# A change to a kernel

A Trainium2 kernel in raw Bass. Each change is traced through the code before it is run; then its result is given, and at the end why.

## The inputs

From the reference program:

~~~python
kernel_name = 'mk_gnn_preln_d2_gnn_r8_59b4fa'
~~~

The reference program's inputs, by name, type and shape:

~~~text
x: float32 [6250, 128]
src: int32 [106250]
dst: int32 [106250]
edge_type_16: int32 [106250]
L0_gnn_W1: float32 [128, 128]
L0_gnn_b1: float32 [128]
L0_gnn_W2: float32 [128, 128]
L0_gnn_b2: float32 [128]
L1_gnn_edge_emb_W: float32 [16, 32]
L1_gnn_msg_W: float32 [128, 160]
L1_gnn_msg_b: float32 [128]
L1_gnn_upd_W: float32 [128, 128]
L1_gnn_upd_b: float32 [128]
L1_gnn_ln_g: float32 [128]
L1_gnn_ln_b: float32 [128]
~~~

## The kernel

This version passes the check below. Parts that the changes do not touch are left out, as marked.

~~~python
import concourse.bass as bass
from concourse import mybir
from contextlib import ExitStack
P = 128
C = 8
GE = C * P
GROUPS_STEP = 4
STEPS_MAIN = 13
BLOCK_C = GROUPS_STEP * C
GROUPS = 2 * STEPS_MAIN * GROUPS_STEP
def gnn_program(nc, N, x, src, dst, first_dst, etype_cols, etype, W1T, b1, W2T, b2, embT, msgWT, msg_b,
                updWT, upd_b, ln_g, ln_b, out):
# ... lines 13 to 19 left out
    F = x.shape[1]
    TILES = x.shape[0] // P
# ... lines 22 to 24 left out
    LAYERS = 3
# ... lines 26 to 29 left out
    WINDOWS = TILES + 1
    COLS = WINDOWS * P + P
    UNITS = []
    while sum(map(len, UNITS)) < BUCKETS:
        at = sum(map(len, UNITS))
        UNITS.append(range(at, at + (7 if len(UNITS) < 4 else 6)))
    U, J = len(UNITS), 7
    R = 13
    assert sum(map(len, UNITS)) == BUCKETS == 4 * R and U % 2 == 0
    assert N + WIN_G <= COLS and N - 1 + WIN_B <= COLS
    HALVES = ((0, 4), (4, 3))
    STEP = 7
    STEPS = TILES // STEP
# ... lines 43 to 45 left out
    with ctx:
        def sb(name, shape, dt=fp32):
            return ctx.enter_context(nc.sbuf_tensor(name, shape, dt))
        def sem(name):
            return ctx.enter_context(nc.semaphore(name))
        def sems(name, n):
            return [sem(f"{name}{k}") for k in range(n)]
        tab = [nc.dram_tensor(f"table{k}", (TILES * P, F if k == 2 else K3 * F), fp32 if k == 2 else bf16,
                              kind="Internal").ap() for k in range(LAYERS)]
# ... lines 55 to 61 stand in the diff
        dst_all = sb("dst_all", [P, GROUPS * C], i32)
        base_all = sb("base_all", [P, GROUPS], i32)
        rel = sb("rel", [P, GROUPS * C])
# ... lines 65 to 111 left out
        agg = sb("agg", [P, COLS])
        x_or_cnt = sb("x_or_cnt", [P, COLS])
        cnt = x_or_cnt[:, :]
        xres = x_or_cnt[:, 0:TILES * F].rearrange("p (t f) -> p t f", f=F)
        htab = sb("htab", [P, TILES, K3 * F], bf16)
        stats = sb("stats", [P, TILES, 6])
# ... lines 118 to 123 stand in the diff
            n = 1
            for d in shape[1:]:
                n *= d
            a = region[0:shape[0], at // 4:(at + n * size + 3) // 4]
# ... lines 128 to 130 left out
            return a, at + (n * size + 3) // 4 * 4
        def carver(region):
            at = [0]
# ... lines 134 to 145 left out
        mean_T = [take([P, n * P]) for _, n in HALVES]
        hslot = [take([P, n, F]) for _, n in HALVES]
        rslot = [take([P, n, F]) for _, n in HALVES]
        oslot = [take([P, n, F]) for _, n in HALVES]
        has_in = [take([1, n * P]) for _, n in HALVES]
        rinv = [take([P, n * P]) for _, n in HALVES]
# ... lines 152 to 185 left out
        edges_in = sem("edges_in")
        x_in = sem("x_in")
        weights_in = sem("weights_in")
        consts = sem("consts")
        cleared = sem("cleared")
        dve_step = sem("dve_step")
        far_ready = sem("far_ready")
        far_known = sem("far_known")
        setup_done = sem("setup_done")
        type_rows_ready = sem("type_rows_ready")
        idx_ready = sems("idx_ready", 4)
        gathered = sems("gathered", 4)
        hot_ready = sems("hot_ready", 4)
        summed = sems("summed", 4)
        types_loaded = sems("types_loaded", 4)
        types_hot_ready = sems("types_hot_ready", 4)
        types_done = sems("types_done", 4)
        pre_ready = sems("pre_ready", 4)
        msgs_ready = sems("msgs_ready", 4)
        added = sems("added", 5)
        counted = sems("counted", 5)
        src_loaded = sems("src_loaded", U)
        src_hot_ready = sem("src_hot_ready")
        dst_hot_ready = sem("dst_hot_ready")
        unit_picked = sem("unit_picked")
        unit_summed = sem("unit_summed")
        pick_done = sems("pick_done", R)
        pick_read = sems("pick_read", R)
        messages_ready = sem("messages_ready")
        in_tile_ready = sem("in_tile_ready")
        before_done = sem("before_done")
        coded_ready = sem("coded_ready")
        table_done = sem("table_done")
        code_f_ready = sem("code_f_ready")
        code_T_done = sem("code_T_done")
        code_T_ready = sem("code_T_ready")
        code_T_stored = sem("code_T_stored")
        fb_idx = sem("fb_idx")
        fb_gathered = sem("fb_gathered")
        fb_types_in = sem("fb_types_in")
        fb_types_hot = sem("fb_types_hot")
        fb_types_done = sem("fb_types_done")
        fb_pre = sem("fb_pre")
        fb_msgs = sem("fb_msgs")
# ... lines 230 to 237 stand in the diff
        post_read = sems("post_read", 2)
        stats_ready = sem("stats_ready")
        std_ready = sem("std_ready")
        norm_ready = sem("norm_ready")
        h_ready = sems("h_ready", 2)
        rest_h = sems("rest_h", 2)
        second_h = sems("second_h", 2)
        parts_ready = sems("parts_ready", 2)
        tr_done = sems("tr_done", 2)
        tr_read = sems("tr_read", 2)
        y_done = sems("y_done", 2)
        z_ready = sems("z_ready", 2)
        scaled = sems("scaled", 2)
        out_ready = sems("out_ready", 2)
        stored = sems("stored", 2)
        out_stored = sems("out_stored", 2)
# ... lines 254 to 256 left out
        FB_ALL = GROUPS * WINDOWS
        block = ctx.enter_context(nc.Block())
        def loop(eng, n, step, peel=False):
            if peel:
                step(0, True)
            with eng.Fori(1 if peel else 0, n) as i:
                step(i, False)
        class Steps:
            def __init__(self, eng):
                self.eng, self.base, self.n = eng, 0, 0
            def done(self, ins):
                ins.then_inc(dve_step, 1)
                self.n += 1
            def wait(self):
                self.eng.wait_ge(dve_step, self.base + self.n)
            def loop(self, n, per, step, peel=False):
                start = self.base + self.n
                def one(i, first):
                    self.base, self.n = i * per + start, 0
                    step(i, first)
                    assert self.n == per, self.n
                loop(self.eng, n, one, peel)
                self.base, self.n = start + n * per, 0
        class Count:
# ... lines 281 to 300 left out
            def before(self, times=1):
                return self(times, 0)
        def tiles(i, h):
            t0, n = HALVES[h]
            return bass.ds(i * STEP + t0, n)
        def nodes(i, h):
            t0, n = HALVES[h]
            return bass.ds(i * (STEP * P) + t0 * P, n * P)
        part = lambda k: slice(k * F, (k + 1) * F)
# ... lines 310 to 314 left out
        def _(sp):
# ... lines 316 to 320 left out
            sp.dma_start(xres, x_v).then_inc(x_in, 16)
# ... lines 322 to 325 left out
            for k, b in enumerate((b1, b2, msg_b, upd_b)):
# ... lines 327 to 329 left out
            def store_codes(b, n):
                sp.wait_ge(code_T_ready, n)
                for k, to in enumerate((src_tab, type_tab)):
                    sp.dma_start(to[bass.ds(b, 1), :, :].rearrange("a t s -> (a t) s"), code_T[:, k * P:(k + 1) * P])\
# ... lines 334 to 369 stand in the diff
                        if layer == 0:
                            sp.wait_ge(code_T_stored, c(32, 32))
                        if not (c.none and u < 2):
                            sp.wait_ge(src_hot_ready, c.unit(u - 2))
                        slots = len(UNITS[u]) * P
                        flat = lambda t: t[bass.ds(b, 1), UNITS[u][0]:UNITS[u][-1] + 1, :].rearrange("a t s -> a (t s)")\
                            .broadcast_to
                        sp.dma_start(src_in[u % 2][:, 0:slots], flat(src_tab)([P, slots])).then_inc(src_loaded[u], 16)
                        if layer == 2:
                            sp.dma_start(btypes_in[u % 2][:, 0:slots], flat(type_tab)([K3 * TYPES, slots]))\
                                .then_inc(src_loaded[u], 16)
                        if layer == 2 and u % 2 == 0:
                            gi = u // 2
                            if gi > 1 or not first:
                                sp.wait_ge(types_hot_ready[(gi + 2) % 4], b if gi < 2 else b + 1)
                            load_types(types_in[gi % 2], b * GROUPS_STEP + (FIRST_GROUP + gi), types_loaded[gi])
# ... lines 386 to 391 stand in the diff
                def fb_step(g, first):
                    if not first:
# ... lines 394 to 400 stand in the diff
                    sp.dma_start(out_v[:, tiles(i, h), :], oslot[h]).then_inc(out_stored[h], 16)
            loop(sp, STEPS, store_out)
            for h in range(2):
# ... lines 404 to 406 left out
        def _(pool):
            def iota(to, pattern, base, mult):
                nc.gpsimd.iota(to, pattern, base=base, channel_multiplier=mult,
# ... lines 410 to 423 left out
            pool.wait_ge(cleared, 2)
            nc.gpsimd.affine_select(out=ident[:, :], in_=ident[:, :], compare_op=ALU.not_equal, fill=1.0,
# ... lines 426 to 437 stand in the diff
            def gather(layer, to, cols, done):
                for c in range(C):
# ... lines 440 to 446 stand in the diff
                    c = Count(pool, layer, b, first)
                    for gi in range(GROUPS_STEP):
                        table_complete(layer)
                        pool.wait_ge(idx_ready[gi], c.here())
# ... lines 451 to 456 stand in the diff
                    far_n = pool.value_load(flag[0:1, 0:1], min_val=0, max_val=P)
                with pool.If(far_n > 0):
                    def fb_step(g, first):
                        g1 = pool.snap(pool.to_reg(g + (layer * GROUPS + 1)))
                        table_complete(layer)
                        pool.wait_ge(fb_idx, g1)
# ... lines 463 to 469 stand in the diff
                    nc.gpsimd.tensor_tensor(oslot[h], oslot[h], xres[:, tiles(i, h), :], ALU.add).then_inc(out_ready[h], 1)
            loop(pool, STEPS, residual)
        @block.scalar
        def _(act):
            def normalise(i, h, to, func, inp, k):
                t0, n = HALVES[h]
                for j in range(n):
                    t = bass.ds(i * STEP + (t0 + j), 1)
                    last = nc.scalar.activation(to[h][:, j:j + 1, :], inp(j, t), func,
                                                bias=nmr[k][:, t], scale=rstd[k][:, t])
                return last
# ... lines 481 to 483 left out
                act.wait_ge(norm_ready, k)
            def first_parts(i, h, layer, what, value):
# ... lines 486 to 500 stand in the diff
                              else [(BUCKETS // R, k) for k in range(BUCKETS // R + 1)])
                    for u in range(U):
                        if layer < 2:
                            for j, t in enumerate(UNITS[u]):
                                act.wait_ge(pick_done[t % R], c.bucket(t))
                                nc.scalar.activation(picked[u % 2][:, j, :], pick_ps[t % 4], ACT.Copy)\
                                    .then_inc(pick_read[t % R], 1)
                            continue
                        act.wait_ge(unit_picked, c.unit(u, since=2))
                        if not (first and u < 2):
                            act.wait_ge(unit_summed, c.unit(u - 2))
                        m = len(UNITS[u])
                        nc.scalar.activation(messages[u % 2][:, 0:m, :], message_ps[u % 2][:, 0:m, :], ACT.Relu)\
                            .then_inc(messages_ready, 1)
                        if u in GROUP_HOT:
                            gi = GROUP_HOT.index(u)
                            act.wait_ge(pre_ready[gi], b + 1)
                            nc.scalar.activation(rows_f[gi % 2], rows_f[gi % 2], ACT.Relu).then_inc(msgs_ready[gi], 1)
                loop(act, B, step, peel=layer != 1)
                if layer == 2:
                    act.wait_ge(far_known, 1)
                    with act.If(act.value_load(flag[0:1, 0:1], min_val=0, max_val=P) > 0):
                        def fb_step(g, first):
# ... lines 524 to 552 stand in the diff
                    if not first:
                        act.wait_ge(post_read[h], i + STEPS)
                    normalise(i, h, hslot, ACT.Relu, x_tiles, 1).then_inc(h_ready[h], 1)
            loop(act, STEPS, input_again, peel=True)
            make_std(3)
            def last_rows(i, first):
                for h in range(2):
                    if not first:
                        act.wait_ge(scaled[h], i)
                    normalise(i, h, rslot, ACT.Identity, lambda j, t: hres[:, t, :], 2).then_inc(z_ready[h], 1)
            loop(act, STEPS, last_rows, peel=True)
        @block.tensor
        def _(pe):
# ... lines 566 to 570 left out
            def window_sum(layer, s):
                for c in range(C):
                    if layer == 2:
                        last = mm(sum_ps[s], rows_f[s][:, c, :], hot[s][:, c, :], c == 0, c == C - 1)
                        continue
                    for k in range(K3):
                        last = mm(sum_ps[s], rows[s][:, c, part(k)], hot_b[s][:, c, :],
# ... lines 578 to 582 left out
            def type_rows_of_group(s):
                for c in range(C):
                    last = mm(type_ps[:, c, :], types_hot[s][:, c * P:(c + 1) * P], type_rows[:, :])
                return last
            def sort_before(n, before):
                pe.wait_ge(in_tile_ready, n)
                if before is not None:
                    pe.wait_ge(code_T_ready, before)
                for c in range(BLOCK_C):
                    last = mm(before_ps, below[:, :], in_tile[:, :, c], c == 0, c == BLOCK_C - 1)
                last.then_inc(before_done, 1)
            def sort_table(n):
                pe.wait_ge(coded_ready, n)
                for c in range(BLOCK_C):
                    last = mm(table_ps, slot_hot[:, c, :], coded[:, :, c], c == 0, c == BLOCK_C - 1)
                last.then_inc(table_done, 1)
            def sort_turn(n):
                pe.wait_ge(consts, CONSTS)
                pe.wait_ge(code_f_ready, n)
                for k in range(2):
                    last = nc.tensor.transpose(code_T_ps[:, k * P:(k + 1) * P], code_f[:, k, :], ident[:, :])
# ... lines 604 to 614 left out
            def slot_sum(layer, u, j):
# ... lines 616 to 622 left out
                for k in range(K3):
                    last = mm(bsum_ps, picked[u % 2][:, j, part(k)], right, begin and k == 0, end and k == K3 - 1)
# ... lines 625 to 629 left out
            for layer in range(LAYERS):
                def unit(c, u):
# ... lines 632 to 639 left out
                    if layer == 2:
                        if u < U:
                            if not (c.first and u < 2):
                                pe.wait_ge(messages_ready, c.unit(u - 2, since=2))
                            for j in range(len(UNITS[u])):
                                last = pick(layer, c, u, j)
# ... lines 646 to 664 left out
                def step(b, first):
                    c = Count(pe, layer, b, first, [
                        [(1, 2), (16 * C, 16 * C)] + [(BUCKETS // R, k) for k in range(BUCKETS // R + 1)],
                        [(16 * C, 16 * C)] + [(BUCKETS // R, k) for k in range(BUCKETS // R + 1)],
                        [(U, k - 2 * B * U) for k in range(-1, U + 1)]][layer])
                    c.first_tile = pe.value_load(first_tile[0:1, bass.ds(b * GROUPS_STEP, 1)], min_val=0,
                                                 max_val=TILES - SPILL)
                    for u in range(U):
                        gi = GROUP_AFTER.index(u) if u in GROUP_AFTER else None
                        if layer == 2 and u in GROUP_HOT:
                            gt = GROUP_HOT.index(u)
                            pe.wait_ge(types_hot_ready[gt], b + 1)
                            if gt > 0 or not first:
                                pe.wait_ge(pre_ready[(gt - 1) % 4], b if gt == 0 else b + 1)
                            type_rows_of_group(gt % 2).then_inc(types_done[gt], 1)
                        unit(c, u)
                        if layer == 0 and u == 1:
                            sort_before(SORT_N(c), c(1, 1))
                        if layer == 0 and u == 5:
                            sort_table(SORT_N(c))
                        if layer == 0 and u == 6:
                            sort_turn(SORT_N(c))
                        if gi is None:
                            continue
                        pe.wait_ge(hot_ready[gi], c.here())
                        if not (c.none and gi == 0):
                            seen_at = c.before() if gi == 0 else c.here()
                            pe.wait_ge(added[(gi + 3) % 4], seen_at)
                            if layer == 0:
                                pe.wait_ge(counted[(gi + 3) % 4], seen_at)
                        if layer == 0:
                            window_count(gi % 2)
                        if layer == 2:
                            pe.wait_ge(msgs_ready[gi], b + 1)
                        else:
                            pe.wait_ge(gathered[gi], c.here(16 * C))
                        window_sum(layer, gi % 2).then_inc(summed[gi], 1)
                    unit(c, U)
# ... lines 703 to 728 left out
                def node_products(h, left, weight, bias, bias_left):
                    for j in range(HALVES[h][1]):
                        at = slice(j * P, (j + 1) * P)
                        mm(post_ps[h][:, j, :], left[h][:, at], weight[:, :], True, False)
                        last = mm(post_ps[h][:, j, :], bias_left(h, at), rows_b[0:1, bias, :], False, True)
                    return last
                def post(i, first):
                    for h in range(2):
                        pe.wait_ge(mean_ready[h], i * 2 + (layer * 2 * STEPS + 2) if layer < 2
                                   else i + (4 * STEPS + 1))
                        if layer == 0 and not first:
                            pe.wait_ge(h_ready[h], i * 2 + (2 * STEPS - 1))
                        if layer > 0 and not first:
                            pe.wait_ge(post_read[h], i + (layer - 1) * STEPS)
                        weight, bias = ((w1, 0), (w2, 1), (wu, 3))[layer]
                        node_products(h, mean_T, weight, bias,
                                      (lambda h, at: has_in[h][0:1, at]) if layer < 2 else (lambda h, at: ones[0:1, :]))\
                            .then_inc(post_done[h], 1)
                loop(pe, STEPS, post, peel=True)
                if layer == 1:
                    def source_part(i, first):
                        for h, (_, n) in enumerate(HALVES):
# ... lines 751 to 753 left out
                            for j in range(n):
                                last = nc.tensor.transpose(tr_ps[h][:, j * P:(j + 1) * P], hslot[h][:, j, :], ident[:, :])
                            last.then_inc(tr_done[h], 1)
                        for h in range(2):
                            pe.wait_ge(tr_read[h], i + 1)
                            if not first:
                                pe.wait_ge(h_ready[h], i * 2 + (4 * STEPS - 1))
                            node_products(h, mean_T, wm, 2, lambda h, at: ones[0:1, :]).then_inc(y_done[h], 1)
                    loop(pe, STEPS, source_part, peel=True)
        @block.vector
        def _(dve):
            steps = Steps(dve)
            V = nc.vector
            def chained(*instructions):
                for make in instructions:
                    steps.done(make())
                    steps.wait()
            def tile_stats(source, i, h):
                t0, n = HALVES[h]
                for j in range(n):
                    t = bass.ds(i * STEP + (t0 + j), 1)
                    last = V.bn_stats(stats[:, t, :], source[:, t, :])
                return last
            def mean_and_var():
                steps.wait()
                steps.done(V.tensor_tensor(mean[:, :], stats[:, :, 1], stats[:, :, 4], ALU.add))
                steps.done(V.tensor_tensor(std[:, :], stats[:, :, 1], stats[:, :, 4], ALU.subtract))
                steps.done(V.tensor_tensor(var[:, :], stats[:, :, 2], stats[:, :, 5], ALU.add))
                steps.wait()
                steps.done(V.tensor_single_scalar(mean[:, :], mean[:, :], 0.5, op=ALU.mult))
                steps.done(V.scalar_tensor_tensor(out=std[:, :], in0=std[:, :], scalar=0.25, in1=std[:, :],
                                                  op0=ALU.mult, op1=ALU.mult))
                steps.wait()
                V.scalar_tensor_tensor(out=var[:, :], in0=var[:, :], scalar=1.0 / F, in1=std[:, :],
                                       op0=ALU.mult, op1=ALU.add).then_inc(stats_ready, 1)
            def make_norm(k):
                dve.wait_ge(std_ready, k + 1)
# ... lines 791 to 806 stand in the diff
                    .then_inc(idx_ready[s], 1)
            per_group = lambda a: a[:, :].rearrange("p (g c) -> p g c", c=C)
            steps.done(V.tensor_tensor(per_group(rel), per_group(dst_all),
                                       base_all[:, :].unsqueeze(2).broadcast_to([P, GROUPS, C]), ALU.subtract))
# ... lines 811 to 814 left out
            chained(lambda: V.tensor_single_scalar(first_tile[:, :], base_all[:, :], 7, op=ALU.arith_shift_right),
                    lambda: V.tensor_single_scalar(first_tile[:, :], first_tile[:, :], TILES - SPILL, op=ALU.min),
# ... lines 817 to 837 left out
            def sort_before_tiles(n):
                dve.wait_ge(before_done, n)
                steps.wait()
                chained(lambda: V.tensor_tensor(prod, seen, before_ps.unsqueeze(2).broadcast_to([P, T, BC]), ALU.add))
                steps.done(V.tensor_tensor(prod, prod, in_tile, ALU.mult))
            def sort_ranks(b):
                steps.wait()
                chained(lambda: V.tensor_reduce(out=rank1[:, bass.ds(b * BC, BC)], in_=prod.rearrange("p t c -> p c t"),
                                                axis=AX.X, op=ALU.add))
            def sort_codes(b, k, own=None):
# ... lines 848 to 850 left out
                if k == 0:
                    steps.done(V.tensor_single_scalar(near, rank, float(P), op=ALU.is_le))
                    steps.done(V.tensor_single_scalar(beyond, rank, float(P), op=ALU.is_gt))
                    steps.wait()
# ... lines 855 to 867 left out
                if k == 1:
                    V.tensor_tensor(slot_hot, columns1_h[:, :].unsqueeze(1).broadcast_to([P, BC, P]),
                                    slot.unsqueeze(2).broadcast_to([P, BC, P]), ALU.is_equal).then_inc(coded_ready, 1)
# ... lines 871 to 888 left out
            dve.wait_ge(x_in, 16)
# ... lines 890 to 908 left out
            chained(lambda: V.tensor_copy(type_p[:, 0, :], product),
                    lambda: V.tensor_tensor(type_f[:, 0, :], product, type_p[:, 0, :], ALU.subtract),
                    lambda: V.tensor_copy(type_p[:, 1, :], type_f[:, 0, :]),
                    lambda: V.tensor_tensor(type_p[:, 2, :], type_f[:, 0, :], type_p[:, 1, :], ALU.subtract),
                    lambda: V.tensor_scalar(type_f[:, 0, :], type_p[:, 0, :], masks[:, 0:1], None, ALU.mult),
                    lambda: V.scalar_tensor_tensor(out=type_f[:, 1, :], in0=type_p[:, 1, :], scalar=masks[:, 1:2],
# ... lines 915 to 924 stand in the diff
                                       cols.unsqueeze(2).broadcast_to([P, C, P]), ALU.is_equal)
            def make_types_hot(s):
# ... lines 927 to 936 stand in the diff
                    if before is not None:
                        dve.wait_ge(added[n - 1], before)
                    V.tensor_tensor(agg[:, window], agg[:, window], ps, ALU.add).then_inc(added[n], 1)
                    if layer == 0:
                        if before is not None:
                            dve.wait_ge(counted[n - 1], before)
                        V.tensor_tensor(cnt[:, window], cnt[:, window], cps, ALU.add).then_inc(counted[n], 1)
                def group_add(gi, b, count, before):
                    dve.wait_ge(summed[gi], count)
                    window_add(gi, b * GROUPS_STEP + (FIRST_GROUP + gi), WIN_G, sum_ps[gi % 2], cnt_ps[gi % 2], before)
                def last_adds(b, count, unit):
# ... lines 948 to 953 stand in the diff
                        [(BUCKETS // R, k) for k in range(BUCKETS // R + 1)],
                        [(32, 32 - 2 * B * 16)] + [(U, k - 2 * B * U) for k in range(-1, U + 1)]][layer])
                    def source_hot(u):
# ... lines 957 to 960 left out
                        elif layer < 2 and not (c.none and u < 2):
# ... lines 962 to 968 left out
                    def destination_hot(u):
# ... lines 970 to 972 left out
                        for j, t in enumerate(UNITS[u]):
                            last = V.tensor_scalar(to[u % 2][:, j, :], numbers[:, :],
                                                   slot_dst[:, bass.ds(b * BUCKETS + t, 1)], None, ALU.is_equal)
                        last.then_inc(dst_hot_ready, 1)
                    def group_hot(gi):
                        g = b * GROUPS_STEP + (FIRST_GROUP + gi)
                        if not (c.none and gi < 2):
                            dve.wait_ge(summed[(gi + 2) % 4], c.before() if gi < 2 else c.here())
# ... lines 981 to 995 left out
                    for u in range(U):
# ... lines 997 to 1003 left out
                        if layer == 0:
# ... lines 1005 to 1014 left out
                            elif u == 4:
                                sort_codes(b + 1, 1, own)
                            elif u == 6:
                                sort_slots(b + 1, n)
                            elif u == 7:
                                sort_turned(b + 1, n, c(32, 32))
                        if u in rows_at:
# ... lines 1022 to 1027 stand in the diff
                    steps.loop(B, SORT_STEPS, main, peel=True)
                else:
                    loop(dve, B, main, peel=True)
# ... lines 1031 to 1033 left out
                if layer == 0:
# ... lines 1035 to 1037 left out
                    steps.wait()
# ... lines 1039 to 1042 left out
                    steps.wait()
                    at = halves[0][0]
# ... lines 1045 to 1066 left out
                with dve.If(far_n > 0):
                    ADDS = 3 * WINDOWS + 1
                    def fb_group(g, first):
# ... lines 1070 to 1078 left out
                        def fb_window(w, first):
                            at = g * WINDOWS + w + (layer * FB_ALL + 1)
                            dve.wait_ge(fb_added, g * ADDS + w * 3 + (layer * ADDS * GROUPS + 1))
                            make_hot(layer, 0, far_w[:, :]).then_inc(fb_hot, 1)
                            dve.wait_ge(fb_hot, at)
                            V.tensor_single_scalar(far_w[:, :], far_w[:, :], float(-P), op=ALU.add).then_inc(fb_added, 1)
                            dve.wait_ge(fb_summed, at)
                            window = bass.ds(w * P, P)
                            V.tensor_tensor(agg[:, window], agg[:, window], sum_ps[0], ALU.add).then_inc(fb_added, 1)
                            if layer == 0:
                                V.tensor_tensor(cnt[:, window], cnt[:, window], cnt_ps[0], ALU.add).then_inc(fb_added, 1)
                            else:
                                dve.engine_nop().then_inc(fb_added, 1)
# ... lines 1092 to 1122 stand in the diff
                            dve.wait_ge(h_ready[h], i + (6 * STEPS + 1))
                        V.tensor_tensor(to[:, tiles(i, h), :], post_ps[h][:, 0:n, :],
                                        xres[:, tiles(i, h), :] if layer == 1 else hslot[h], ALU.add).then_inc(post_read[h], 1)
# ... lines 1126 to 1134 stand in the diff
                    def transposed(i, first):
                        for h, (_, n) in enumerate(HALVES):
                            dve.wait_ge(tr_done[h], i + 1)
# ... lines 1138 to 1145 stand in the diff
                            V.tensor_tensor(xres[:, tiles(i, h), :], xres[:, tiles(i, h), :],
                                            b_all[:, :].unsqueeze(1).broadcast_to([P, n, F]), ALU.add)
                            dve.wait_ge(z_ready[h], i + (STEPS + 1))
                            if not first:
                                dve.wait_ge(out_stored[h], i * 16)
                            V.tensor_tensor(oslot[h], rslot[h], g_all[:, :].unsqueeze(1).broadcast_to([P, n, F]), ALU.mult)\
                                .then_inc(scaled[h], 1)
                    loop(dve, STEPS, scale, peel=True)
def kernel(**inputs):
# ... lines 1155 to 1159 left out
    N, F = a["x"].shape
# ... lines 1161 to 1192 left out
~~~

## The check

Each version is built for the chip and then run in the instruction-level simulator with its race detector on. The run must end, and the outputs must be finite and agree with the reference within bounds. A version can fail by a data race, a semaphore race, a deadlock, NaN or inf, wrong values, a read of memory that it has not written, or a refusal by the build. The simulator fills memory that was never written with NaN and refuses most reads of bytes that still belong to an earlier tile. The race detector takes semaphore waits and drains, with what follows from them, as order. Queue order serves between TensorE's matmuls and transposes, except in the row-tile case below; on another engine it does not order a compute instruction's write after an earlier compute instruction's read, whatever the distance. It also counts as data races, when nothing orders them, two engines on one PSUM bank and 32-partition quadrant, reads included; two matmuls from different row tiles of one tiling mode into one bank and quadrant; and two Pool instructions in which different Q7 cores both read or both write the same 16 partitions, the cores being counted from each operand's start partition. A wait on an engine's compute instruction covers its earlier compute instructions. Most reads of SBUF or PSUM bytes last written under another tensor's name are refused, padding included.

## Change 1, to the kernel above

~~~diff
--- before.py
+++ after.py
@@ -55,7 +55,9 @@
         tab_v = [t.rearrange("(t p) f -> p t f", p=P) for t in tab]
         src_tab = nc.dram_tensor("src_tab", (B + 1, BUCKETS, P), bf16, kind="Internal").ap()
         type_tab = nc.dram_tensor("type_tab", (B + 1, BUCKETS, P), bf16, kind="Internal").ap()
-        rinv_tab = nc.dram_tensor("rinv_tab", (1, TILES * P), fp32, kind="Internal").ap()
+        degree_tab = nc.dram_tensor("degree_tab", (P, TILES), fp32, kind="Internal").ap()
+        rinv_tab = nc.dram_tensor("rinv_tab", (P, TILES), fp32, kind="Internal").ap()
+        one_row = lambda t: t.rearrange("p t -> (p t)").rearrange("(a n) -> a n", a=1)
         x_v = x.rearrange("(t p) f -> p t f", p=P)
         out_v = out.rearrange("(t p) f -> p t f", p=P)
         src_all = sb("src_all", [P, (GROUPS + 2) * C], i32)
@@ -118,6 +120,8 @@
         mean = sb("mean", [P, TILES])
         var = sb("var", [P, TILES])
         std = sb("std", [P, TILES])
+        degree = sb("degree", [P, TILES])
+        at_least_1 = sb("at_least_1", [P, TILES])
         rstd = [sb(f"rstd{k}", [P, TILES]) for k in range(3)]
         nmr = [sb(f"nmr{k}", [P, TILES]) for k in range(3)]
         def carve(region, at, shape, dt, size):
@@ -230,8 +234,9 @@
         fb_hot = sem("fb_hot")
         fb_summed = sem("fb_summed")
         fb_added = sem("fb_added")
-        rinv_ready = sems("rinv_ready", 2)
-        rinv_stored = sems("rinv_stored", 2)
+        sums_cleared = sem("sums_cleared")
+        degree_ready = sem("degree_ready")
+        degree_moved = sem("degree_moved")
         rinv_loaded = sems("rinv_loaded", 2)
         mean_ready = sems("mean_ready", 2)
         post_done = sems("post_done", 2)
@@ -334,36 +339,25 @@
                         .then_inc(code_T_stored, 16)
             def load_types(to, g, done):
                 sp.dma_start(to, etype[bass.ds(g, 1), :, :].rearrange("a r e -> (a r) e")).then_inc(done, 16)
-            def store_table(layer):
-                def step(i, first):
-                    for h in range(2):
-                        if layer == 1:
-                            sp.wait_ge(rinv_ready[h], i + 1)
-                            sp.dma_start(rinv_tab[:, nodes(i, h)], rinv[h][0:1, :]).then_inc(rinv_stored[h], 16)
-                    for h, (_, n) in enumerate(HALVES):
+            def store_table(i, layer):
+                for h in range(2):
+                    if layer == 2:
+                        sp.wait_ge(h_ready[h], i * 2 + (layer * 2 * STEPS + 1))
+                    else:
                         sp.wait_ge(parts_ready[h], i + (layer * STEPS + 1))
-                        sp.dma_start(tab_v[layer][:, tiles(i, h), :], oslot[h] if layer == 2 else htab[:, tiles(i, h), :])\
-                            .then_inc(stored[h], 16)
-                loop(sp, STEPS, step)
-            def load_rinv(layer):
-                for h in range(2):
-                    sp.wait_ge(rinv_stored[h], 16 * STEPS)
+                    sp.dma_start(tab_v[layer][:, tiles(i, h), :], oslot[h] if layer == 2 else htab[:, tiles(i, h), :])\
+                        .then_inc(stored[h], 16)
+            def load_rinv(i, layer, first=False):
+                for h, (_, n) in enumerate(HALVES):
+                    if not first:
+                        sp.wait_ge(mean_ready[h], i * 2 + layer * 2 * STEPS if layer < 2 else i + 4 * STEPS)
+                    sp.dma_start(rinv[h], one_row(rinv_tab)[:, nodes(i, h)].broadcast_to([P, n * P])).then_inc(rinv_loaded[h], 16)
+            def load_all_rinv(layer):
                 sp.wait_ge(added[4], (layer + 1) * B)
-                def step(i, first):
-                    for h, (_, n) in enumerate(HALVES):
-                        if not first:
-                            sp.wait_ge(mean_ready[h], i * 2 + 2 * STEPS if layer == 1 else i + 4 * STEPS)
-                        sp.dma_start(rinv[h], rinv_tab[:, nodes(i, h)].broadcast_to([P, n * P])).then_inc(rinv_loaded[h], 16)
-                loop(sp, STEPS, step, peel=True)
+                loop(sp, STEPS, lambda i, first: load_rinv(i, layer, first), peel=True)
             store_codes(0, 1)
+            loop(sp, STEPS, lambda i, first: store_table(i, 0))
             for layer in range(LAYERS):
-                if layer == 2:
-                    load_rinv(1)
-                store_table(layer)
-                if layer == 1:
-                    for h in range(2):
-                        sp.wait_ge(rinv_ready[h], STEPS)
-                    sp.dma_start(xres, x_v).then_inc(x_in, 16)
                 def step(b, first):
                     c = Count(sp, layer, b, first, [(32, 32)] if layer == 0 else [])
                     for u in range(U):
@@ -386,6 +380,25 @@
                         if layer == 0 and u == U - 1:
                             store_codes(b + 1, b + 2)
                 loop(sp, B, step, peel=layer != 1)
+                if layer == 0:
+                    sp.wait_ge(degree_ready, 1)
+                    sp.dma_start(one_row(degree_tab), cnt[0:1, 0:TILES * P]).then_inc(degree_moved, 16)
+                    sp.wait_ge(degree_moved, 16)
+                    sp.dma_start(degree[:, :], degree_tab).then_inc(degree_moved, 16)
+                    sp.wait_ge(degree_ready, 2)
+                    sp.dma_start(rinv_tab, degree[:, :]).then_inc(degree_moved, 16)
+                    sp.wait_ge(degree_moved, 48)
+                    for i in range(3):
+                        load_rinv(i, 0, i == 0)
+                    with sp.Fori(3, STEPS) as i:
+                        load_rinv(i, 0)
+                        store_table(i - 3, 1)
+                    for i in range(STEPS - 3, STEPS):
+                        store_table(i, 1)
+                    sp.dma_start(xres, x_v).then_inc(x_in, 16)
+                elif layer == 1:
+                    load_all_rinv(1)
+                    loop(sp, STEPS, lambda i, first: store_table(i, 2))
             sp.wait_ge(far_known, 1)
             with sp.If(sp.value_load(flag[0:1, 0:1], min_val=0, max_val=P) > 0):
                 sp.wait_ge(added[4], LAYERS * B)
@@ -394,7 +407,7 @@
                         sp.wait_ge(fb_types_hot, g)
                     load_types(types_in[0], g, fb_types_in)
                 loop(sp, GROUPS, fb_step, peel=True)
-            load_rinv(2)
+            load_all_rinv(2)
             def store_out(i, first):
                 for h in range(2):
                     sp.wait_ge(out_ready[h], i + 1)
@@ -426,12 +439,13 @@
                                     base=0, pattern=[[-1, P]], channel_multiplier=1).then_inc(consts, 1)
             nc.gpsimd.affine_select(out=below[:, :], in_=below[:, :], compare_op=ALU.is_gt, fill=0.0,
                                     base=0, pattern=[[1, P]], channel_multiplier=-1).then_inc(consts, 1)
-            def second_parts(layer):
-                def step(i, first):
-                    for h in range(2):
-                        pool.wait_ge(rest_h[h], i + (layer * STEPS + 1))
-                        nc.gpsimd.tensor_copy(htab[:, tiles(i, h), part(1)], rslot[h]).then_inc(second_h[h], 1)
-                loop(pool, STEPS, step)
+            def clear_sums(layer):
+                for i in range(STEPS):
+                    for h, (t0, n) in enumerate(HALVES):
+                        at = (i * STEP + t0) * P
+                        pool.wait_ge(mean_ready[h], i * 2 + (layer * 2 * STEPS + 1))
+                        nc.gpsimd.memset(agg[:, at:at + n * P], 0.0).then_inc(sums_cleared, 1)
+                nc.gpsimd.memset(agg[:, TILES * P:], 0.0).then_inc(sums_cleared, 1)
             def table_complete(layer):
                 for h in range(2):
                     pool.wait_ge(stored[h], 16 * STEPS * (layer + 1))
@@ -440,7 +454,7 @@
                     nc.gpsimd.indirect_dma_start(
                         out=to[:, c, :], out_offset=None, in_=tab[layer],
                         in_offset=bass.IndirectOffsetOnAxis(ap=cols[:, c:c + 1], axis=0)).then_inc(done, 16)
-            second_parts(0)
+            nc.gpsimd.memset(agg[:, :], 0.0).then_inc(sums_cleared, 1)
             for layer in range(LAYERS):
                 to = rows_f if layer == 2 else rows
                 def step(b, first):
@@ -451,6 +465,10 @@
                         if not (c.none and gi < 2):
                             pool.wait_ge(summed[(gi + 2) % 4], c.before() if gi < 2 else c.here())
                         gather(layer, to[gi % 2], idx[gi % 2], gathered[gi])
+                        if c.none and gi == 1:
+                            for h in range(2):
+                                pool.wait_ge(h_ready[h], 2 * STEPS)
+                            nc.gpsimd.memset(cnt, 0.0).then_inc(sums_cleared, 1)
                 loop(pool, B, step, peel=layer == 0)
                 if layer == 0:
                     pool.wait_ge(far_known, 1)
@@ -463,7 +481,7 @@
                         gather(layer, to[0], fb_idx_cols, fb_gathered)
                     loop(pool, GROUPS, fb_step)
                 if layer < 2:
-                    second_parts(layer + 1)
+                    clear_sums(layer)
             def residual(i, first):
                 for h in range(2):
                     pool.wait_ge(scaled[h], i + 1)
@@ -486,15 +504,25 @@
                 what.then_inc(h_ready[h], 1)
                 act.wait_ge(h_ready[h], i * 2 + (layer * 2 * STEPS + 1))
                 nc.scalar.activation(htab[:, tiles(i, h), part(0)], value[h], ACT.Copy).then_inc(h_ready[h], 1)
+            def second_parts(i, layer):
+                for h in range(2):
+                    act.wait_ge(rest_h[h], i + (layer * STEPS + 1))
+                    nc.scalar.activation(htab[:, tiles(i, h), part(1)], rslot[h], ACT.Copy).then_inc(second_h[h], 1)
+            def table_steps(layer, step):
+                step(0, True, False)
+                with act.Fori(1, STEPS - 1) as i:
+                    second_parts(i - 1, layer)
+                    step(i, False, False)
+                second_parts(STEPS - 2, layer)
+                step(STEPS - 1, False, True)
+                second_parts(STEPS - 1, layer)
             x_tiles = lambda j, t: xres[:, t, :]
             act.wait_ge(consts, CONSTS)
             make_std(1)
-            def first_rows(i, first):
+            def first_rows(i, first, last):
                 for h in range(2):
-                    if not first:
-                        act.wait_ge(rest_h[h], i)
                     first_parts(i, h, 0, normalise(i, h, hslot, ACT.Relu, x_tiles, 0), hslot)
-            loop(act, STEPS, first_rows, peel=True)
+            table_steps(0, first_rows)
             for layer in range(LAYERS):
                 def step(b, first):
                     c = Count(act, layer, b, first, [(U, k - 2 * B * U) for k in range(-1, U + 1)] if layer == 2
@@ -524,29 +552,31 @@
                             act.wait_ge(fb_pre, g + 1)
                             nc.scalar.activation(rows_f[0], rows_f[0], ACT.Relu).then_inc(fb_msgs, 1)
                         loop(act, GROUPS, fb_step)
-                def layer0_rows(i, first):
+                def layer0_rows(i, first, last):
                     for h in range(2):
                         act.wait_ge(post_done[h], i + 1)
-                        act.wait_ge(rest_h[h], i + STEPS)
                         first_parts(i, h, 1, nc.scalar.activation(hslot[h], post_ps[h][:, 0:HALVES[h][1], :], ACT.Relu),
                                     hslot)
-                def layer1_rows(i, first):
+                def layer1_h(i, first):
                     for h in range(2):
                         if not first:
                             act.wait_ge(tr_done[h], i)
                         normalise(i, h, hslot, ACT.Relu, x_tiles, 1).then_inc(z_ready[h], 1)
+                def layer1_rows(i, first, last):
+                    if not last:
+                        layer1_h(i + 1, False)
                     for h in range(2):
                         act.wait_ge(y_done[h], i + 1)
                         if not first:
-                            act.wait_ge(rest_h[h], i + 2 * STEPS)
                             act.wait_ge(stored[h], i * 16 + 16 * 2 * STEPS)
                         first_parts(i, h, 2, nc.scalar.activation(oslot[h], post_ps[h][:, 0:HALVES[h][1], :], ACT.Copy),
                                     oslot)
                 if layer == 0:
-                    loop(act, STEPS, layer0_rows)
+                    table_steps(1, layer0_rows)
                 elif layer == 1:
                     make_std(2)
-                    loop(act, STEPS, layer1_rows, peel=True)
+                    layer1_h(0, True)
+                    table_steps(2, layer1_rows)
             act.wait_ge(added[4], LAYERS * B)
             def input_again(i, first):
                 for h in range(2):
@@ -791,16 +821,28 @@
                 chained(lambda: V.reciprocal(rstd[k][:, :], std[:, :]))
                 V.scalar_tensor_tensor(out=nmr[k][:, :], in0=mean[:, :], scalar=-1.0, in1=rstd[k][:, :],
                                        op0=ALU.mult, op1=ALU.mult).then_inc(norm_ready, 1)
-            def later_parts(i, layer, value, before=lambda i: None):
-                n = i + layer * STEPS
+            def rests(i, layer, value, first=False):
                 for h in range(2):
                     dve.wait_ge(h_ready[h], i * 2 + (layer * 2 * STEPS + 2))
+                    if not (first and layer == 0):
+                        dve.wait_ge(parts_ready[h], i + layer * STEPS)
                     V.tensor_tensor(rslot[h], value[h], htab[:, tiles(i, h), part(0)], ALU.subtract).then_inc(rest_h[h], 1)
+            def third_parts(i, layer):
                 for h in range(2):
-                    dve.wait_ge(second_h[h], n + 1)
+                    dve.wait_ge(second_h[h], i + (layer * STEPS + 1))
                     V.tensor_tensor(htab[:, tiles(i, h), part(2)], rslot[h], htab[:, tiles(i, h), part(1)], ALU.subtract)\
                         .then_inc(parts_ready[h], 1)
-                    dve.wait_ge(parts_ready[h], n + 1)
+            def table_steps(layer, step, value):
+                step(0, True)
+                step(1, False)
+                rests(0, layer, value, True)
+                with dve.Fori(2, STEPS) as i:
+                    step(i, False)
+                    third_parts(i - 2, layer)
+                    rests(i - 1, layer, value)
+                third_parts(STEPS - 2, layer)
+                rests(STEPS - 1, layer, value)
+                third_parts(STEPS - 1, layer)
             dve.wait_ge(edges_in, EDGE_LOADS)
             for s in range(2):
                 V.tensor_copy(idx[s][:, :], src_all[:, (FIRST_GROUP + s) * C:(FIRST_GROUP + s + 1) * C])\
@@ -915,10 +957,7 @@
                                                    in1=type_f[:, 0, :], op0=ALU.mult, op1=ALU.add))
             V.scalar_tensor_tensor(out=type_rows[:, :], in0=type_p[:, 2, :], scalar=masks[:, 2:3], in1=type_f[:, 1, :],
                                    op0=ALU.mult, op1=ALU.add).then_inc(type_rows_ready, 1)
-            loop(dve, STEPS, lambda i, first: later_parts(i, 0, hslot))
-            for h in range(2):
-                dve.wait_ge(h_ready[h], 2 * STEPS)
-            steps.done(V.memset(cnt, 0.0))
+            table_steps(0, lambda i, first: None, hslot)
             def make_hot(layer, s, cols):
                 to = hot[s][:, :, :] if layer == 2 else hot_b[s]
                 return V.tensor_tensor(to, (columns if layer == 2 else columns_b)[:, :].unsqueeze(1).broadcast_to([P, C, P]),
@@ -927,10 +966,6 @@
                 return V.tensor_scalar(types_hot[s], types_in[s], type_no[:, 0:1], None, ALU.is_equal)
             far_n = None
             for layer in range(LAYERS):
-                for h in range(2):
-                    if layer > 0:
-                        dve.wait_ge(mean_ready[h], layer * 2 * STEPS)
-                chained(lambda: V.memset(agg[:, :], 0.0))
                 def window_add(n, at, size, ps, cps, before):
                     base = dve.value_load(base_all[0:1, bass.ds(at, 1)], min_val=0, max_val=N)
                     window = bass.ds(base, size)
@@ -948,6 +983,7 @@
                     group_add(3, b, count, count)
                     dve.wait_ge(unit_summed, unit)
                     window_add(4, b * GROUPS_STEP, WIN_B, bsum_ps, bcnt_ps, count)
+                cleared_at = 2 if layer == 0 else 2 + layer * (2 * STEPS + 1)
                 def main(b, first):
                     c = Count(dve, layer, b, first, [(16, 16), (16 * C, 16 * C)] + [
                         [(1, 2), (32, 32)] + [(BUCKETS // R, k) for k in range(BUCKETS // R + 1)],
@@ -1022,6 +1058,8 @@
                             group_rows(rows_at.index(u))
                         if u - 1 in GROUP_AFTER[:3]:
                             gi = GROUP_AFTER.index(u - 1)
+                            if first and gi == 0:
+                                dve.wait_ge(sums_cleared, cleared_at)
                             group_add(gi, b, c.here(), None if c.none and gi == 0 else c.before() if gi == 0 else c.here())
                 rows_at = GROUP_HOT if layer == 2 else GROUP_AFTER
                 if layer == 0:
@@ -1092,31 +1130,26 @@
                         loop(dve, WINDOWS, fb_window)
                     loop(dve, GROUPS, fb_group)
                     dve.wait_ge(fb_added, (layer + 1) * ADDS * GROUPS)
-                def post(i, first):
-                    for h, (_, n) in enumerate(HALVES):
+                if layer == 0:
+                    dve.engine_nop().then_inc(degree_ready, 1)
+                    dve.wait_ge(degree_moved, 32)
+                    chained(lambda: V.tensor_single_scalar(at_least_1[:, :], degree[:, :], 1.0, op=ALU.max),
+                            lambda: V.reciprocal(at_least_1[:, :], at_least_1[:, :]))
+                    V.scalar_tensor_tensor(out=degree[:, :], in0=degree[:, :], scalar=1.0, in1=at_least_1[:, :],
+                                           op0=ALU.min, op1=ALU.mult).then_inc(degree_ready, 1)
+                def means(i, first):
+                    for h in range(2):
                         at = nodes(i, h)
                         if layer == 2 and first:
                             dve.wait_ge(y_done[h], STEPS)
                         elif layer > 0 or not first:
                             dve.wait_ge(post_done[h], i + layer * STEPS)
-                        if layer == 0:
-                            chained(lambda: V.tensor_single_scalar(mean_T[h], cnt[:, at], 1.0, op=ALU.max),
-                                    lambda: V.reciprocal(mean_T[h], mean_T[h]))
-                            if not first:
-                                dve.wait_ge(rinv_stored[h], i * 16)
-                            V.scalar_tensor_tensor(out=rinv[h], in0=cnt[:, at], scalar=1.0, in1=mean_T[h],
-                                                   op0=ALU.min, op1=ALU.mult).then_inc(rinv_ready[h], 1)
-                            dve.wait_ge(rinv_ready[h], i + 1)
-                        else:
-                            dve.wait_ge(rinv_loaded[h], i * 16 + 16 * ((layer - 1) * STEPS + 1))
+                        dve.wait_ge(rinv_loaded[h], i * 16 + 16 * (layer * STEPS + 1))
                         V.tensor_tensor(mean_T[h], agg[:, at], rinv[h], ALU.mult).then_inc(mean_ready[h], 1)
                         if layer < 2:
                             V.tensor_single_scalar(has_in[h], rinv[h][0:1, :], 0.0, op=ALU.is_gt).then_inc(mean_ready[h], 1)
-                    if layer == 0:
-                        later_parts(i, 1, hslot)
-                        return
+                def residual(i):
                     to = xres if layer == 1 else hres
-                    dve.wait_ge(x_in, 32)
                     for h, (_, n) in enumerate(HALVES):
                         dve.wait_ge(post_done[h], i + (layer * STEPS + 1))
                         if layer == 2:
@@ -1126,9 +1159,15 @@
                         dve.wait_ge(post_read[h], i + ((layer - 1) * STEPS + 1))
                         steps.done(tile_stats(to, i, h))
                 if layer == 0:
-                    steps.loop(STEPS, 4, post, peel=True)
+                    table_steps(1, means, hslot)
                     continue
-                steps.loop(STEPS, 2, post, peel=True)
+                dve.wait_ge(x_in, 32)
+                means(0, True)
+                with dve.Fori(1, STEPS) as i:
+                    means(i, False)
+                    residual(i - 1)
+                steps.n += 2 * (STEPS - 2)
+                residual(STEPS - 1)
                 mean_and_var()
                 make_norm(layer)
                 if layer == 1:
@@ -1138,8 +1177,7 @@
                             if not first:
                                 dve.wait_ge(y_done[h], i)
                             V.tensor_copy(mean_T[h], tr_ps[h][:, 0:n * P]).then_inc(tr_read[h], 1)
-                        later_parts(i, 2, oslot)
-                    loop(dve, STEPS, transposed, peel=True)
+                    table_steps(2, transposed, oslot)
                 else:
                     def scale(i, first):
                         for h, (_, n) in enumerate(HALVES):
~~~

### Trace

1. The hunks in order.
 - Tables: `degree_tab` and `rinv_tab` (P, TILES), plus the `one_row` view.
 - SBUF: `degree` and `at_least_1`.
 - Semaphores: `rinv_ready` and `rinv_stored` go; `sums_cleared`, `degree_ready` and `degree_moved` arrive.
 - SP: `store_table(i, layer)` waits `h_ready` for layer 2. Reciprocals are loaded in layer 0 too. The degree round trip and a 3-deep interleave are new.
 - Pool: it clears `agg` and `cnt` and no longer writes second parts.
 - ACT: it takes over `second_parts`, in `table_steps`, and `layer1_h` runs one step ahead.
 - DVE: `later_parts` is split into `rests` and `third_parts`. Memsets go, a `sums_cleared` wait comes, and degree arithmetic and `means`/`residual` are pipelined.

2. Degree layout. SP writes row 0 of `cnt` flat, so element p*TILES+t becomes `degree[p,t]`. The store uses the same layout and `one_row(rinv_tab)` reads it flat, so node numbers agree. `degree_moved` goes 16, 32, 48. Each DMA is issued after the previous one is complete: SP waits 16, and `degree_ready` 2 follows DVE's wait for 32. The `engine_nop` reaches the engine, and a wait on it covers the earlier count adds. Growth is two [P, TILES] fp32 tensors, which is small.

3. Clears. Can a group be added before the memset? Layer 0: Pool increments for `agg`, then for `cnt` after the gather of gi 1, giving 2. DVE waits 2 before the first `group_add`. Pool reaches that memset without needing any add, since the `summed` wait is skipped under `c.none`. The `cnt` clear waits `h_ready` 2*STEPS, so ACT has read all of `xres`. Layers 1 and 2 expect 2+(2S+1) and 2+2(2S+1), with S = STEPS. `clear_sums` makes 2S+1 increments each time, each after `mean_ready` at 2i+1, the product that reads `agg`. These agree. A Pool memset on SBUF is legal.

4. Does layer 0's node phase deadlock? SP loads 0 with no `mean_ready` wait, then 1 and 2, waiting `mean_ready` 2 and 4. DVE does means(0), means(1), rests(0). ACT does row 0, then `second_parts(0)` on `rest_h` S+1, then row 1. DVE trip i=2 does means(2), third(0), rests(1). SP trip i=3 waits `mean_ready` 6, already reached by means(2), loads 3, then stores 0 after third(0). A middle load i needs only store i-4 before it. The tail stores S-3..S-1 follow third(S-3)..third(S-1). Nothing cycles.

5. Slot reuse on ACT. The `rest_h` wait before overwriting `hslot` is gone. `second_parts(i-1)` runs before `step(i)` and waits for `rest_h` of i-1, so DVE has read the value; this also covers `oslot` in layer 2. `layer1_h(i+1)` waits `tr_done` i+1 before it rewrites `hslot`. DVE's `rests(i)` waits `parts_ready` of i-1 before it rewrites `rslot`. Within the loops these close.

6. Layers 1 and 2 residuals. means(i) waits post_done of i-1, residual(i-1) reads that result, and PE's post(i) waits `post_read`. Two steps are traced in the loop, 2*(S-2) are added, then two more come: 2S in all, matching the increments. `x_in` 32 is waited before the loop.

7. The layer 2 table: `sp.wait_ge(h_ready[h], i * 2 + (layer * 2 * STEPS + 1))`. For i=S-1 the value is 6S-1, the increment of the ACT copy into `oslot`. The old code waited `parts_ready` at 3S. Do `stored` at 48S and the end of SP's stores still imply the split is finished? At 6S-1 the part 0 copy, `rests(S-1)` (write `rslot`), `second_parts(S-1)` (read it) and `third_parts(S-1)` (read it) may all be outstanding.

8. What starts next? Pool's `table_complete(2)` is satisfied by `stored`. Its `idx_ready[gi]` and `summed` waits at b=0 concern index preparation and sums, not visibly the final `rslot` reads. The gather then writes `rows_f[0]`. SP likewise goes on to `src_in`, `btypes_in` and `types_in[0]` with waits that refer to earlier layers or units. None of these printed waits names `rest_h`, `second_h` or `parts_ready`.

9. The same seam on DVE: `later_parts` ended with `dve.wait_ge(parts_ready[h], n + 1)`, but `table_steps` ends with `third_parts(STEPS - 1, layer)` and no wait. The loop-top `mean_ready` wait and the chained memset also went. For layers 0 and 1 SP's loads follow a `parts_ready` wait, so a DVE wait on `src_loaded` would close it. In layer 2 that chain is cut by step 7. DVE queue order does not place a later write after an earlier read.

10. Do the buffers share bytes? `hslot`, `rslot` and `oslot` come from `take`, carved from a `region` by byte offset in a helper made for overlays. The lines for `rows_f`, `hot` and `src_in` are left out. If any overlaps `rslot` (or `oslot`, which `rests(S-1)` reads), the write races with the final split reads. With separate bytes, everything traced closes.

11. Weighing. Counts, clears, the degree path and progress all hold. The exposed place is the end of the layer 2 table, where edge-phase writes may start before the last `rslot` reads. The overlay style makes shared bytes likelier than not, though unproved. The forecast is a data race there, with a pass if the left-out layout keeps these buffers apart.

Verdict before the run: it fails with a data race (chance of passing: 46 in 100).

### Result

The version passed the check.

## Why change 1 passed

A near version failed with a data race:

~~~text
RaceCondition: Single-core race (core 0)
READ(agg) without proper synchronization with prior op WRITE(agg) which is Pool instruction #870, but this READ is only synchronized with Pool instructions through #453.
Prior Instruction I-1346 :  PL Memset out=[dt.float32@agg_set+6272:[[6528, 128], [1, 256]]] mode=Const constant=0  update:S[sums_cleared]++1
Current Instruction I-8693 : DVE TensorTensor out=[dt.float32@agg_set:R[DVE_tmp_8696][[6528, 128], [1, 128]]] in=[dt.float32@agg_set:R[DVE_tmp_8696][[6528, 128], [1, 128]], dt.float32@banks_set:[[4096, 128], [1, 128]]] op=AluOpType.add  update:S[added2]++1
~~~

From that version to this one:

~~~diff
--- before.py
+++ after.py
@@ -441,5 +441,4 @@
                                     base=0, pattern=[[1, P]], channel_multiplier=-1).then_inc(consts, 1)
             def clear_sums(layer):
-                nc.gpsimd.memset(agg[:, TILES * P:], 0.0).then_inc(sums_cleared, 1)
                 for i in range(STEPS):
                     for h, (t0, n) in enumerate(HALVES):
@@ -447,4 +446,5 @@
                         pool.wait_ge(mean_ready[h], i * 2 + (layer * 2 * STEPS + 1))
                         nc.gpsimd.memset(agg[:, at:at + n * P], 0.0).then_inc(sums_cleared, 1)
+                nc.gpsimd.memset(agg[:, TILES * P:], 0.0).then_inc(sums_cleared, 1)
             def table_complete(layer):
                 for h in range(2):
~~~

The easiest place to break was the clear of `agg` between layers, now on Pool while the adds stay on DVE. Each of the 14 slice memsets follows its own `pool.wait_ge(mean_ready[h], i * 2 + (layer * 2 * STEPS + 1))`. The tail memset, `agg[:, TILES * P:]`, has no wait of its own, and no product reads those columns. It is safe because it is issued after those waits: `mean_ready` is raised by DVE products that follow all of the layer's adds. The check's text supplies the rule: a wait on an engine's compute instruction covers its earlier compute instructions.

The near version puts the tail memset ahead of the loop. Its message names that instruction: I-1346 starts at column 6272 and covers 256 of 6528, so TILES is 49 and STEPS is 7. The other party, I-8693, is the DVE add that raises `added2`. It is likely an add of the layer still in progress, because Pool leaves the edge loop once its gathers are issued, without waiting for that layer's last adds. A clear there is not ordered with those adds.

DVE's `cleared_at` values, 2, 17 and 32, are the same in both orders. They protect the next layer's adds only, so the position of the tail memset decides the case.

On a chip. No chip run of this version is shown, and a pass in the simulator leaves that open.

The trace in hindsight. Steps 7 to 11 carried the wrong forecast. Step 7 rightly found that `sp.wait_ge(h_ready[h], i * 2 + (layer * 2 * STEPS + 1))` reaches 6S-1 before the last split reads finish. Step 10 admitted that shared bytes were unproved, yet step 11 called them "likelier than not". Between `rslot` or `oslot` and the edge buffers, a missing wait is a race only if a later access touches the same bytes. The printed `take` lines show that the node buffers are carved from a region, but name no edge buffer over `rslot` or `oslot`. The run reports no race there. It does not say whether separate bytes or another wait is the reason.

Step 3 is also imprecise in one part. It says that all 2S+1 increments come "each after `mean_ready` at 2i+1". Only 2S = 14 do so directly. The line `nc.gpsimd.memset(agg[:, TILES * P:], 0.0).then_inc(sums_cleared, 1)` stands after the loop without a wait of its own. Asking which earlier adds touch columns from `TILES * P` up would have shown that its place in Pool's order is what protects it.

To carry over. When a clear moves to another engine, check for every piece, above all the one no product reads, that a wait places it after the old phase's last adds, apart from the count that guards the next phase. Before a missing wait between two SBUF buffers is counted as a race, look for a line that shows that they share bytes; for PSUM banks and for two Pool instructions the check's text has rules that need no shared bytes.
